# A change to a kernel

A Trainium2 kernel in raw Bass. Each change is traced through the code before it is run; then its result is given, and at the end why.

## The inputs

The reference program's inputs, by name, type and shape:

~~~text
x: float32 [2, 256, 256]
fside_BxSxS_0: float32 [2, 256, 256]
ctx_1024: float32 [2, 4096, 256]
L0_xattn_Wq: float32 [256, 256]
L0_xattn_bq: float32 [256]
L0_xattn_Wk: float32 [256, 256]
L0_xattn_bk: float32 [256]
L0_xattn_Wv: float32 [256, 256]
L0_xattn_bv: float32 [256]
L0_xattn_Wp: float32 [256, 256]
L0_xattn_bp: float32 [256]
L0_attn_q_w: float32 [256, 256]
L0_attn_q_b: float32 [256]
L0_attn_k_w: float32 [256, 256]
L0_attn_k_b: float32 [256]
L0_attn_v_w: float32 [256, 256]
L0_attn_v_b: float32 [256]
L0_attn_o_w: float32 [256, 256]
L0_attn_o_b: float32 [256]
L0_ffn_w1s: float32 [256, 1024]
L0_ffn_w2s: float32 [256, 1024]
L0_ffn_w3s: float32 [1024, 256]
L0_ffn_W1: float32 [8, 256, 1024]
L0_ffn_W2: float32 [8, 256, 1024]
L0_ffn_W3: float32 [8, 1024, 256]
L0_ffn_Wg: float32 [256, 8]
L1_xattn_w_q: float32 [256, 256]
L1_xattn_b_q: float32 [256]
L1_xattn_w_k: float32 [256, 256]
L1_xattn_b_k: float32 [256]
L1_xattn_w_v: float32 [256, 256]
L1_xattn_b_v: float32 [256]
L1_xattn_w_o: float32 [256, 256]
L1_xattn_b_o: float32 [256]
L1_attn_Wqkv: float32 [768, 256]
L1_attn_bqkv: float32 [768]
L1_attn_Wout: float32 [256, 256]
L1_attn_bout: float32 [256]
L1_attn_Wimp: float32 [1, 256]
L1_attn_bimp: float32 [1]
L1_attn_Walpha: float32 [16, 256]
L1_attn_balpha: float32 [16]
L1_attn_spike_threshold: float32 []
L1_attn_log_k: float32 [16]
L1_attn_qk_scale: float32 []
L1_ffn_W_r: float32 [256, 256]
L1_ffn_W_k: float32 [256, 256]
L1_ffn_W_v: float32 [256, 256]
L1_ffn_mu_r: float32 [256]
L1_ffn_mu_k: float32 [256]
L2_xattn_Wq: float32 [256, 256]
L2_xattn_bq: float32 [256]
L2_xattn_Aq: float32 [16, 256]
L2_xattn_Bq: float32 [256, 16]
L2_xattn_Wf: float32 [512, 256]
L2_xattn_bf: float32 [512]
L2_xattn_Af: float32 [16, 256]
L2_xattn_Bf: float32 [512, 16]
L2_xattn_Wp: float32 [256, 256]
L2_xattn_bp: float32 [256]
L2_xattn_Ap: float32 [16, 256]
L2_xattn_Bp: float32 [256, 16]
L2_attn_W_in: float32 [256, 1024]
L2_attn_conv_w: float32 [512, 1, 4]
L2_attn_conv_b: float32 [512]
L2_attn_W_x: float32 [512, 33]
L2_attn_W_dt: float32 [512, 1]
L2_attn_b_dt: float32 [512]
L2_attn_A_log: float32 [16]
L2_attn_D: float32 [512]
L2_attn_W_out: float32 [512, 256]
L2_ffn_Wg: float32 [256, 8]
L2_ffn_W1: float32 [8, 256, 1024]
L2_ffn_b1: float32 [8, 1024]
L2_ffn_W2: float32 [8, 1024, 256]
L2_ffn_b2: float32 [8, 256]
L3_xattn_q_w: float32 [256, 256]
L3_xattn_k_w: float32 [256, 256]
L3_xattn_norm_w: float32 [256]
L3_xattn_gate_w: float32 [256, 256]
L3_xattn_gate_b: float32 [256]
L3_attn_Wq: float32 [256, 512]
L3_attn_Wk: float32 [256, 512]
L3_attn_Wv: float32 [256, 512]
L3_attn_Wo: float32 [512, 256]
L3_ffn_Wq: float32 [256, 256]
L3_ffn_Wk_c: float32 [256, 64]
L3_ffn_Wv_c: float32 [256, 64]
L3_ffn_Wk: float32 [64, 256]
L3_ffn_Wv: float32 [64, 256]
L3_ffn_Wo: float32 [256, 256]
L3_ffn_W_shared_in: float32 [256, 1024]
L3_ffn_W_shared_out: float32 [512, 256]
L3_ffn_W1_shared: float32 [256, 1024]
L3_ffn_W2_experts: float32 [8, 512, 256]
L3_ffn_Wg_gate: float32 [256, 2]
L3_ffn_We_gate: float32 [256, 8]
L3_ffn_group_bias: float32 [2]
L3_ffn_expert_bias: float32 [8]
L3_ffn_norm1_w: float32 [256]
L3_ffn_norm2_w: float32 [256]
~~~

## The kernel

This version passes the check below. Parts that the changes do not touch are left out, as marked.

~~~python
from contextlib import ExitStack, contextmanager
import concourse.bass as bass
import numpy as np
from concourse import mybir
F32 = mybir.dt.float32
ACT = mybir.ActivationFunctionType
ALU = mybir.AluOpType
AX = mybir.AxisListType
P = 128
B = 2
T = 256
C = 256
H = 16
KC = C // P
NT = B * T // P
NTOK = B * T
TB = T // P
S = 4096
ST = S // P
E = 8
FF = 1024
FC = FF // P
MASKED = -1.0e30
BEFORE = {}
def release(nc):
    if id(nc) in BEFORE:
        BEFORE.pop(id(nc)).close()
@contextmanager
def stage(nc, *names):
    es = ExitStack()
    k = nc.next_id()
    sems = [es.enter_context(nc.semaphore(f"{n}_{k}")) for n in names]
    with nc.Block() as block:
        yield (block, *sems)
    nums = [s.num for s in sems]
    run = [nums[0]]
    for n in nums[1:] + [None]:
        if n is None or n != run[-1] + 1:
            nc.gpsimd.sem_clear(range(run[0], run[-1] + 1))
            run = []
        run.append(n)
    release(nc)
    BEFORE[id(nc)] = es
@contextmanager
def turns(nc, n):
    with nc.Fori(0, n) as i:
        yield i
        nc.all_engine_barrier()
class Steps:
    def __init__(self, engine, done):
        self.engine, self.done, self.n = engine, done, 0
    def __call__(self, instruction):
        self.n += 1
        instruction.then_inc(self.done, 1)
        self.engine.wait_ge(self.done, self.n)
class Pool:
    def __init__(self, nc, es, prefix):
        self.nc, self.es, self.prefix = nc, es, prefix
    def sb(self, name, shape, dt=F32):
        return self.es.enter_context(self.nc.sbuf_tensor(f"{self.prefix}_{name}", shape, dt))
    def ps(self, name, shape, dt=F32):
        return self.es.enter_context(self.nc.psum_tensor(f"{self.prefix}_{name}", shape, dt))
@contextmanager
def pool(nc, prefix):
    with ExitStack() as es:
        yield Pool(nc, es, prefix)
def load(nc, pairs, vector=None, pool_engine=None, late=None):
    vector, pool_engine = vector or [], pool_engine or []
    with stage(nc, "loaded_sp", "loaded_act", "dve_done", "pool_done") as (block, loaded_sp, loaded_act, dve_done, pool_done):
        @block.sync
        def _(sp):
            for dst, src in pairs[0::2]:
                sp.dma_start(dst, src).then_inc(loaded_sp, 16)
            if late:
                late[0].start(sp, late[1])
            sp.wait_ge(loaded_sp, 16 * len(pairs[0::2]))
        @block.scalar
        def _(act):
            for dst, src in pairs[1::2]:
                act.dma_start(dst, src).then_inc(loaded_act, 16)
            if pairs[1::2]:
                act.wait_ge(loaded_act, 16 * len(pairs[1::2]))
        @block.vector
        def _(dve):
            for n, one in enumerate(vector):
                one().then_inc(dve_done, 1)
                dve.wait_ge(dve_done, n + 1)
        @block.gpsimd
        def _(gp):
            for n, one in enumerate(pool_engine):
                one().then_inc(pool_done, 1)
                gp.wait_ge(pool_done, n + 1)
def load_ahead(sp, pairs, loaded):
    for dst, src in pairs:
        sp.dma_start(dst, src).then_inc(loaded, 16)
    if pairs:
        sp.wait_ge(loaded, 16 * len(pairs))
def normalize(nc, K, X, xn, xnT, eps, rms=False, w=None):
    with pool(nc, f"nrm{nc.next_id()}") as p:
        stats = p.sb("stats", [P, NT, 6])
        mv = p.sb("mv", [P, NT, 2])
        var = p.sb("var", [P, NT])
        sd = p.sb("sd", [P, NT])
# ... lines 104 to 109 stand in the diff
            def _(dve):
                step = Steps(dve, dve_step)
                for t in range(NT):
                    nc.vector.bn_stats(stats[:, t, :], X[:, t, :]).then_inc(dve_step, 1)
                step.n = NT
                dve.wait_ge(dve_step, step.n)
                for t in range(NT):
                    nc.vector.bn_aggr(mv[:, t, :], stats[:, t, :]).then_inc(dve_step, 1)
                step.n += NT
                dve.wait_ge(dve_step, step.n)
                if rms:
                    step(nc.vector.tensor_tensor(shift[:], mv[:, :, 0], mv[:, :, 0], ALU.mult))
                    step(nc.vector.tensor_tensor(shift[:], shift[:], mv[:, :, 1], ALU.add))
                    nc.vector.tensor_scalar(var[:], shift[:], eps, None, ALU.add).then_inc(var_ready, 1)
                else:
                    nc.vector.tensor_scalar(var[:], mv[:, :, 1], eps, None, ALU.add).then_inc(var_ready, 1)
                dve.wait_ge(sd_ready, 1)
                step(nc.vector.reciprocal(rstd[:], sd[:]))
                for t in range(NT):
                    if rms:
                        step(nc.vector.tensor_scalar(xn[:, t, :], X[:, t, :], rstd[:, t:t + 1], None, ALU.mult))
                        nc.vector.tensor_tensor(xn[:, t, :], xn[:, t, :], w[:, :], ALU.mult).then_inc(rows_ready, 1)
                    else:
                        nc.vector.tensor_scalar(xn[:, t, :], X[:, t, :], mv[:, t, 0:1], rstd[:, t:t + 1],
                                                ALU.subtract, ALU.mult).then_inc(rows_ready, 1)
                if xnT is not None:
                    dve.wait_ge(turned, 1)
                    nc.vector.tensor_copy(xnT[:, 0, :], psT[:, 0, :]).then_inc(stored, 1)
            @block.scalar
            def _(act):
                act.wait_ge(var_ready, 1)
                nc.scalar.activation(sd[:], var[:], ACT.Sqrt).then_inc(sd_ready, 1)
                if xnT is not None:
                    act.wait_ge(turned, 1)
                    nc.scalar.copy(xnT[:, 1, :], psT[:, 1, :]).then_inc(stored, 1)
            @block.tensor
# ... lines 146 to 151 stand in the diff
                        last = nc.tensor.transpose(psT[:, k, t * P:(t + 1) * P], xn[:, t, k * P:(k + 1) * P], K["ident"])
                last.then_inc(turned, 1)
def gemms(nc, K, jobs, ring=4, loads=(), vector=(), scalar=(), await_loads=None):
    with pool(nc, f"gem{nc.next_id()}") as p:
        banks = p.ps("banks", [P, ring, 512])
        turn = [sum(1 for j in jobs[:n] if j[4] == jobs[n][4]) for n in range(len(jobs))]
        with stage(nc, "product_ready", "dve_took", "act_took", "dve_step", "act_step", "loaded") as \
                (block, product_ready, dve_took, act_took, dve_step, act_step, loaded):
            took = {"v": dve_took, "s": act_took}
            def view(n):
                return banks[0:jobs[n][0], n % ring, 0:jobs[n][1]]
            @block.sync
            def _(sp):
                load_ahead(sp, loads, loaded)
                if await_loads:
                    await_loads.wait(sp)
            @block.tensor
            def _(pe):
                for n, (_, _, terms, _, _) in enumerate(jobs):
                    if n >= ring:
                        pe.wait_ge(took[jobs[n - ring][4]], turn[n - ring] + 1)
                    for i, term in enumerate(terms):
                        if term[0] == "turn":
                            _, rows, at = term
                            last = nc.tensor.transpose(view(n)[:, at:at + rows.shape[0]], rows, K["ident"])
                        elif len(term) > 2:
                            lhsT, rhs, at, first, final = term
                            last = nc.tensor.matmul(view(n)[:, at:at + rhs.shape[1]], lhsT, rhs, start=first, stop=final)
                        else:
                            last = nc.tensor.matmul(view(n), *term, start=i == 0, stop=i == len(terms) - 1)
                    last.then_inc(product_ready, 1)
            @block.vector
            def _(dve):
                step = Steps(dve, dve_step)
                for one in vector:
                    step(one())
                for n, job in enumerate(jobs):
                    if job[4] == "v":
                        dve.wait_ge(product_ready, n + 1)
                        job[3](view(n), step).then_inc(dve_took, 1)
            @block.scalar
            def _(act):
                step = Steps(act, act_step)
                for one in scalar:
                    step(one())
                for n, job in enumerate(jobs):
                    if job[4] == "s":
                        act.wait_ge(product_ready, n + 1)
                        job[3](view(n), step).then_inc(act_took, 1)
def vcopy(nc, dst):
    return lambda ps, step: nc.vector.tensor_copy(dst, ps)
def scopy(nc, dst):
    return lambda ps, step: nc.scalar.copy(dst, ps)
def vadd(nc, dst, other):
    return lambda ps, step: nc.vector.tensor_tensor(dst, ps, other, ALU.add)
def vbias(nc, dst, bias):
    return lambda ps, step: nc.vector.tensor_scalar(dst, ps, bias, None, ALU.add)
def sbias(nc, dst, bias):
    return lambda ps, step: nc.scalar.activation(dst, ps, ACT.Identity, bias=bias)
def project_T(W, n_out, xT, evac, engine, cols=NTOK, kc=KC):
    return [(P, cols, [(W[:, k, m * P:(m + 1) * P], xT[:, k, 0:cols]) for k in range(kc)], evac(m), engine)
            for m in range(n_out // P)]
def project_rows(W, n_out, xT, evac, engine, bias=None, tiles=NT, kc=KC, ones=None):
    extra = [(ones, bias)] if bias is not None else []
    return [(P, n_out, [(xT[:, k, t * P:(t + 1) * P], W[:, k, 0:n_out]) for k in range(kc)] + extra, evac(t), engine)
            for t in range(tiles)]
BF16 = mybir.dt.bfloat16
Q_PARTS = (0, 0, 0, 1, 1, 2)
K_PARTS = (0, 1, 2, 0, 1, 0)
D = C // H
STACK = 6 * D
SHIFT = STACK
PLAIN_ROWS = STACK + 3
def store_parts(nc, K, jobs, SLOTS=6, loads=(), kept=(), follow=(), vector=()):
    made = [n for n, job in enumerate(jobs) if isinstance(job[2], list)]
    with pool(nc, f"prt{nc.next_id()}") as p:
        RING = 4
        banks = p.ps("banks", [P, RING, 512])
        keeps = p.ps("keeps", [P, 2, 512])
        left = p.sb("left", [P, 2, 512])
# ... lines 232 to 352 left out
def long_attention(nc, K, items, outs, scale, key_loads, value_loads, blocks=(), blocks_before=None, lead=4):
# ... lines 354 to 365 left out
    with pool(nc, f"sta{nc.next_id()}") as p:
# ... lines 367 to 383 left out
        with stage(nc, "pool_step", "max_product", "score_ready", "max_taken", "max_ready", "max_split", "max_turned", "shifted", "probs_ready",
# ... lines 385 to 428 left out
            def _(pe):
# ... lines 430 to 467 left out
                def turn(h):
# ... lines 469 to 473 left out
                    for c in range(COLS):
                        last = nc.tensor.matmul(psM[SHIFT:SHIFT + 3, c * P:(c + 1) * P], split[:, h % MR, c, :], K["ident16"], start=True, stop=True)
# ... lines 476 to 604 left out
def short_attention(nc, K, q, k, v, attT, scale, mask, HP, next_loads=()):
# ... lines 606 to 620 left out
    with pool(nc, f"sht{nc.next_id()}") as p:
# ... lines 622 to 632 left out
        with stage(nc, "z_cleared", "pool_step", "max_split", "m_ready", "s_ready", "max_taken", "max_turned", "shifted", "probs_ready", "o_ready", "o_copied",
# ... lines 634 to 658 left out
            def _(pe):
# ... lines 660 to 673 left out
                def scores(m, s):
                    if m is not None:
                        if m >= 2:
                            pe.wait_ge(max_taken, m - 1)
                        if mask:
                            for j in range(2):
                                nc.tensor.matmul(psM[:, m % 2, j, 0:W], K["ident16"], K["steps16_q"], start=True, stop=False)
                    if s is not None:
# ... lines 682 to 684 left out
                        if mask:
                            for j in range(2):
                                nc.tensor.matmul(psS[:, j, 0:W], K["ident16"], K["steps16_k"], start=True, stop=False)
# ... lines 688 to 697 left out
                def turn_maxima(g):
# ... lines 699 to 701 left out
                    for t in range(TB):
                        last = nc.tensor.matmul(psT[:, t * P:(t + 1) * P], Z[:, g % 2, t].rearrange("p h d -> p (h d)"), K["ident16"], start=True, stop=True)
# ... lines 704 to 858 left out
def alibi_attention(nc, K, X, arrays, specs, own, ahead):
    with pool(nc, "l0a") as p:
        xn = p.sb("xn", [P, NT, C])
        xnT = p.sb("xnT", [P, KC, NTOK])
# ... lines 863 to 868 left out
        normalize(nc, K, X, xn, xnT, 1e-5)
# ... lines 870 to 959 left out
                    nc.vector.tensor_tensor(parts[:, n % KSLOTS, 2, :], left[:, n % 2, :], parts[:, n % KSLOTS, 1, :], ALU.subtract).then_inc(third_ready, 1)
                def rest(n):
                    dve.wait_ge(first_ready, n + 1)
                    if n >= 2:
                        dve.wait_ge(third_ready, n - 1)
                    nc.vector.scalar_tensor_tensor(out=left[:, n % 2, :], in0=psK[:, n % KRING, :], scalar=bias(n), in1=parts[:, n % KSLOTS, 0, :],
                                                   op0=ALU.add, op1=ALU.subtract).then_inc(rest_ready, 1)
                    if n:
                        third(n - 1)
                def add(v):
                    i = v // 2
                    dve.wait_ge(value_product, v + 1)
                    if v % 2 == 0 and i >= VSLOTS:
                        dve.wait_ge(values_stored[i % VSLOTS], 64 * (i // VSLOTS))
                    for j in range(2):
                        last = nc.vector.tensor_tensor(rows[:, i % VSLOTS, v % 2 * 2 + j, :, 0:D], psV[:, v % VRING, j * C:(j + 1) * C].rearrange("p (h d) -> p h d", h=H),
                                                       w["bv"].rearrange("p (h d) -> p h d", h=H), ALU.add)
                    last.then_inc(added, 1)
                dve.wait_ge(padded, 2)
                for m in range(KC):
                    rest(m)
                for i in range(len(steps)):
                    for m in range(KC):
                        rest(KC + i * KC + m)
                    add(2 * i)
                    add(2 * i + 1)
                third(NK - 1)
            @block.sync
            def _(sp):
                def store_keys(n, dst):
                    sp.wait_ge(third_ready, n + 1)
                    sp.dma_start(dst, parts[:, n % KSLOTS, :, :]).then_inc(keys_stored[n % KSLOTS], 16)
                for dst, src in loads:
                    sp.dma_start(dst, src).then_inc(context_loaded, 16)
                for m in range(KC):
                    store_keys(m, q_jobs[m][1])
                for i, (b, n) in enumerate(steps):
                    for m in range(KC):
                        store_keys(KC + i * KC + m, keys_at(b, m, n * 512, 512))
                    sp.wait_ge(added, 2 * i + 2)
                    for g in range(4):
                        sp.dma_start(scrv[b, g, :, 4 * n:4 * n + 4, :], rows[:, i % VSLOTS, :, 4 * g:4 * g + 4, :].rearrange("p t h d -> p t (h d)")).then_inc(values_stored[i % VSLOTS], 16)
                for i in range(KSLOTS):
                    sp.wait_ge(keys_stored[i], 16 * len(range(i, NK, KSLOTS)))
                for i in range(VSLOTS):
                    sp.wait_ge(values_stored[i], 64 * len(range(i, len(steps), VSLOTS)))
                sp.wait_ge(context_loaded, 16 * len(loads))
def cross_attention(nc, K, X, arrays, specs, own, ahead, name):
    raw = name == "L0_xattn"
    KT = ST + (TB if raw else 0)
    scrq = nc.dram_tensor(f"{name}_queries", (3, C, NTOK), BF16, kind="Internal").ap()
    scrk = nc.dram_tensor(f"{name}_keys", (B, 3, C, KT * P), BF16, kind="Internal").ap()
    scrv = arrays["ctxV"] if raw else nc.dram_tensor(f"{name}_values", (B, 4, P, ST, P), F32, kind="Internal").ap()
    def keys_at(b, k, n, w):
        return scrk[b, :, k * P:(k + 1) * P, n:n + w].rearrange("s p n -> p s n")
    def context(b, k, n):
        return arrays["ctxT"][b, k * P:(k + 1) * P, n:n + 512]
    with pool(nc, name) as p:
        w = Weights(nc, p, name, arrays, specs, now=False)
        attT = p.sb("attT", [P, 4, NTOK])
        qS = p.sb("qS", [PLAIN_ROWS, H, NTOK], BF16)
        side_values = p.sb("side_values", [P, NT, 512]) if raw else None
        kst = [p.sb(f"kst{i}", [PLAIN_ROWS, KT * P], BF16) for i in range(4)]
        V = [p.sb("V0", [P, ST, P])]
        def key_loads(i, cols=slice(0, KT * P)):
            return key_pieces(kst[i % 4], scrk[i // H], i % H, cols)
        def value_loads(g):
            return [(V[g % 3][:], scrv[g // 4, g % 4])]
        query_loads = stack_pieces(qS, scrq, Q_PARTS)
        key_ones = [lambda engine, i=i: engine.memset(kst[i][SHIFT:], 1.0) for i in range(4)]
        def shift_zeros(engine):
            return engine.memset(qS[SHIFT:], 0.0)
        with pool(nc, name + "q") as p1:
            xn = p1.sb("xn", [P, NT, C])
            xnT = p1.sb("xnT", [P, KC, NTOK])
            q_terms = [[(w["q"][:, k, m * P:(m + 1) * P], xnT[:, k, :]) for k in range(KC)] for m in range(KC)]
            q_at = [scrq[:, m * P:(m + 1) * P, :].rearrange("s p n -> p s n") for m in range(KC)]
            if raw:
                sideT = p1.sb("sideT", [P, KC, NTOK])
                first = p1.sb("first", [P, S])
                K["open"]([lambda: shift_zeros(nc.vector), lambda: key_ones[0](nc.vector)], [lambda i=i: key_ones[i](nc.gpsimd) for i in (1, 2, 3)],
                          w.loads + [(sideT[:, k, :], arrays["sideT"][k * P:(k + 1) * P, :]) for k in range(KC)]
                          + [(first[:, n:n + 1024], arrays["ctxT"][0, 0:P, n:n + 1024]) for n in range(0, S, 1024)])
                normalize(nc, K, X, xn, xnT, 1e-5)
                store_parts(nc, K, [(P, 512, first[:, n:n + 512], None, keys_at(0, 0, n, 512)) for n in range(0, S, 512)]
                            + [(P, NTOK, q_terms[m], w["bq"][:, m:m + 1], q_at[m]) for m in range(KC)]
                            + [(P, T, [(w["k"][:, k, m * P:(m + 1) * P], sideT[:, k, b * T:(b + 1) * T]) for k in range(KC)],
                                w["bk"][:, m:m + 1], keys_at(b, m, S, T)) for b in range(B) for m in range(KC)],
                            vector=K["casts"],
                            follow=[(S // 512, key_loads(0, slice(0, S))), (S // 512 + KC, query_loads),
                                    (S // 512 + KC + B * KC, key_loads(0, slice(S, KT * P)))],
                            kept=[([(sideT[:, k, t * P:(t + 1) * P], w["v"][:, k, :]) for k in range(KC)], side_values[:, t, :], w["bv"]) for t in range(NT)])
            else:
                cxT = [p1.sb(f"cxT{b}", [P, KC, S]) for b in range(B)]
                def context_loads(b):
                    return [(cxT[b][:, k, n:n + S // 2], arrays["ctxT"][b, k * P:(k + 1) * P, n:n + S // 2]) for n in (0, S // 2) for k in range(KC)]
                load(nc, w.loads + context_loads(0))
                normalize(nc, K, X, xn, xnT, 1e-5)
                project_context(nc, K, w, list(zip(q_terms, q_at)), cxT, context_loads(1), keys_at, scrv,
                                [lambda: shift_zeros(nc.gpsimd)] + [lambda i=i: key_ones[i](nc.gpsimd) for i in range(4)],
                                query_loads, key_loads(0))
        with pool(nc, name + "a") as p1:
            V += [p1.sb(f"V{i}", [P, ST, P]) for i in (1, 2)]
            def value(b, h, kt):
                if kt >= ST:
                    return side_values[:, b * TB + kt - ST, 32 * h:32 * h + 32]
                return V[(b * H + h) // 4 % 3][:, kt, 32 * (h % 4):32 * (h % 4) + 32]
            items = [LongItem(b * H + h, KT, qS[:, h, b * T:(b + 1) * T], kst[(b * H + h) % 4], lambda kt, b=b, h=h: value(b, h, kt))
                     for b in range(B) for h in range(H)]
            blocks = [(context(b, k, n), keys_at(b, k, n, 512)) for b, k in ((0, 1), (1, 0), (1, 1)) for n in range(0, S, 512)] if raw else []
            long_attention(nc, K, items, [attT[:, g, b * T:(b + 1) * T] for b in range(B) for g in range(4)], 0.25,
                           key_loads, value_loads, blocks, lambda i: i // 8 * 8)
        add_to_residual(nc, K, X, w["o"], attT, 4, w["bo"])
def lora_attention(nc, K, X, arrays, specs, own, ahead):
    with pool(nc, "l2x") as p:
        xn = p.sb("xn", [P, NT, C])
        xnT = p.sb("xnT", [P, KC, NTOK])
        side = p.sb("side", [P, NT, C])
        sideT = p.sb("sideT", [P, KC, NTOK])
        v = p.sb("v", [P, NT, 512])
        attT = p.sb("attT", [P, 4, NTOK])
        q = p.sb("q", [P, 4, NTOK])
        k = p.sb("k", [P, 4, NTOK])
        lowq = p.sb("lowq", [16, NTOK])
        lowf = p.sb("lowf", [16, NTOK])
        lowp = p.sb("lowp", [16, NTOK])
        w = Weights(nc, p, "L2_xattn", arrays, specs,
                    [(side[:, t, :], arrays["ctx"][t // TB, (t % TB) * P:(t % TB + 1) * P, :]) for t in range(NT)])
        normalize(nc, K, X, xn, xnT, 1e-5)
        gemms(nc, K, turn_all(K, side, NT, C, lambda k, t0: vcopy(nc, sideT[:, k, :]), "v"))
        def low(dst, A, xT, kc):
            return (16, NTOK, [(A[:, k, :], xT[:, k, :]) for k in range(kc)],
                    lambda ps, step: nc.scalar.mul(dst[:], ps, 1.0 / 16.0), "s")
        gemms(nc, K, [low(lowq, w["Aq"], xnT, KC), low(lowf, w["Af"], sideT, KC)])
        gemms(nc, K, heads_T(nc, w["q"], w["bq"], xnT, q, extra=lambda m: (w["Bq"][:, 0, m * P:(m + 1) * P], lowq[:]))
              + heads_T(nc, w["k"], w["bk"], sideT, k, extra=lambda m: (w["Bk"][:, 0, m * P:(m + 1) * P], lowf[:]))
              + [(P, 512, [(sideT[:, k, t * P:(t + 1) * P], w["v"][:, k, :]) for k in range(KC)]
                  + [(lowf[:, t * P:(t + 1) * P], w["Bv"][:, 0, :])], vadd(nc, v[:, t, :], w["bv"]), "v")
                 for t in range(NT)])
        short_attention(nc, K, q, k, v, attT, 0.25, True, 32, ahead)
        gemms(nc, K, [low(lowp, w["Ap"], attT, 4)])
        gemms(nc, K, [(P, C, [(attT[:, k, t * P:(t + 1) * P], w["o"][:, k, :]) for k in range(4)]
                       + [(lowp[:, t * P:(t + 1) * P], w["Bp"][:, 0, :]), (K["ones"][0:1, :], w["bo"])],
                       vadd(nc, X[:, t, :], X[:, t, :]), "v") for t in range(NT)])
def complex_attention(nc, K, X, arrays, specs, own, ahead):
    with pool(nc, "l3a") as p:
        w = Weights(nc, p, "L3_attn", arrays, specs)
        xn = p.sb("xn", [P, NT, C])
        xnT = p.sb("xnT", [P, KC, NTOK])
        q = p.sb("q", [P, 4, NTOK])
        k = p.sb("k", [P, 4, NTOK])
        v = p.sb("v", [P, NT, 1024])
        attT = p.sb("attT", [P, 8, NTOK])
        normalize(nc, K, X, xn, xnT, 1e-5)
        gemms(nc, K, heads_T(nc, w["q"], None, xnT, q) + heads_T(nc, w["k"], None, xnT, k)
              + [(P, 512, [(xnT[:, k, t * P:(t + 1) * P], w["v"][:, k, n * 512:(n + 1) * 512]) for k in range(KC)],
                  vadd(nc, v[:, t, n * 512:(n + 1) * 512], w["bv"][:, n * 512:(n + 1) * 512]), "v")
                 for t in range(NT) for n in range(2)])
        short_attention(nc, K, q, k, v, attT, 0.25, True, 64, ahead)
        gemms(nc, K, project_rows(w["o"], C, attT, lambda t: vadd(nc, X[:, t, :], X[:, t, :]), "v", kc=8))
def channel_mix(nc, K, X, arrays, specs, own, ahead):
    with pool(nc, "l1f") as p:
        w = own or Weights(nc, p, "L1_ffn", arrays, specs)
        xn = p.sb("xn", [P, NT, C])
        xnT = p.sb("xnT", [P, KC, NTOK])
        prev = p.sb("prev", [P, KC, NTOK])
        xr = p.sb("xr", [P, KC, NTOK])
# ... lines 1127 to 1132 left out
        normalize(nc, K, X, xn, xnT, 1e-5)
# ... lines 1134 to 1173 left out
def routed_geglu(nc, K, X, arrays, specs, own, ahead):
    SLOTS = NT + E - 1
    RING = 3
    with pool(nc, "l0f") as p:
        xn = p.sb("xn", [P, NT, C])
        xnT = p.sb("xnT", [P, KC, NTOK])
# ... lines 1180 to 1211 left out
        normalize(nc, K, X, xn, xnT, 1e-5)
        gemms(nc, K, project_rows(w["gate"], E, xnT, lambda t: vcopy(nc, logits[:, t, :]), "v"))
        with pool(nc, "exp") as p2:
# ... lines 1215 to 1219 left out
            with stage(nc, "dve_step", "cleared", "chosen_ready", "counts_ready", "spots_ready", "spread", "spread_copied", "index_ready",
# ... lines 1221 to 1238 left out
                def _(pe):
# ... lines 1240 to 1266 left out
                    def gather(s):
# ... lines 1268 to 1270 left out
                        for k in range(KC):
                            for t in range(NT):
                                last = nc.tensor.matmul(psX[:, k * P:(k + 1) * P], xn[:, t, k * P:(k + 1) * P], place[:, t, :], start=t == 0, stop=t == NT - 1)
# ... lines 1274 to 1425 left out
def hyperbolic_attention(nc, K, X, arrays, specs, own, ahead):
    NQ = 2 * H
    NAMES = ("qE", "kE", "qH", "kH")
    with pool(nc, "l1a") as p:
# ... lines 1430 to 1436 left out
        with pool(nc, "l1b") as p1:
            xn = p1.sb("xn", [P, NT, C])
            xnT = p1.sb("xnT", [P, KC, NTOK])
# ... lines 1440 to 1452 left out
            normalize(nc, K, X, xn, xnT, 1e-5)
# ... lines 1454 to 1527 left out
def hyperbolic_softmax(nc, K, turned, coef, spikes, v, attT, ahead):
# ... lines 1529 to 1538 left out
    with pool(nc, "hyp") as p:
# ... lines 1540 to 1555 left out
        with stage(nc, "spikes_spread", "spikes_copied", "hyper_ready", "reach_ready", "root_in", "root_ready", "sum_ready", "log_ready", "square_ready",
# ... lines 1557 to 1565 left out
            def _(pe):
# ... lines 1567 to 1579 left out
                def scores(k):
                    slot_free("plain", k)
                    for j in range(2):
                        nc.tensor.matmul(pair("plain", k)[:, j, :], K["ident16"], K["steps16_q"], start=True, stop=False)
# ... lines 1584 to 1722 left out
def pooled_attention(nc, K, X, arrays, specs, own, ahead):
    NKT = TB + ST
    with pool(nc, "l3x") as p:
        xn = p.sb("xn", [P, NT, C])
# ... lines 1727 to 1737 left out
        with pool(nc, "l3y") as p1:
            w = Weights(nc, p1, "L3_xattn", arrays, specs, late=(K["sp_loads"], turned_loads(0) + context_loads(0)))
            xnT = p1.sb("xnT", [P, KC, NTOK])
            q1 = p1.sb("q1", [P, KC, NTOK])
            normalize(nc, K, X, xn, xnT, 1e-5)
            normalize(nc, K, xn, zn, znT, 1e-6, rms=True, w=w["norm_w"])
# ... lines 1744 to 1747 left out
        pooled_softmax(nc, K, X, xn, q2, alpha, zn, znT, cx, cxT, context_loads(1), turned_loads(1), NKT)
def pooled_softmax(nc, K, X, xn, q2, alpha, zn, znT, cx, cxT, next_loads, turned_loads, NKT):
# ... lines 1750 to 1762 left out
        return sum(1 for kind, _, u in order[:n + 1] if by_dve(kind, u) == dve)
    with pool(nc, "l3z") as p:
# ... lines 1765 to 1772 left out
        with stage(nc, "next_loaded", "turned_loaded", "unit_ready", "dve_took", "act_took", "top_step", "top_ready", "exp_ready", "h_ready",
# ... lines 1774 to 1842 left out
            def _(dve):
                tops_done = Steps(dve, top_step)
                blend = Steps(dve, blend_step)
                for n, (kind, i, u) in enumerate(order):
# ... lines 1847 to 1864 left out
                    if kind == "probs" and u == PU - 1:
# ... lines 1866 to 1869 left out
                        blend(nc.vector.scalar_tensor_tensor(out=h, in0=psH[:, i % 2, 0:C], scalar=one, in1=xn[:, i, :], op0=ALU.mult, op1=ALU.subtract))
                        blend(nc.vector.tensor_tensor(h, h, alpha[:, i, :], ALU.mult))
                        blend(nc.vector.tensor_tensor(h, h, xn[:, i, :], ALU.add))
                        nc.vector.tensor_tensor(X[:, i, :], X[:, i, :], h, ALU.add).then_inc(blended, 1)
                dve.wait_ge(blended, NT)
def state_space(nc, K, X, arrays, specs, own, ahead):
# ... lines 1876 to 1878 left out
    with pool(nc, "l2s") as p:
        w = own or Weights(nc, p, "L2_attn", arrays, specs)
        xn = p.sb("xn", [P, NT, C])
        xnT = p.sb("xnT", [P, KC, NTOK])
# ... lines 1883 to 1892 left out
        normalize(nc, K, X, xn, xnT, 1e-5)
# ... lines 1894 to 1999 left out
def expert_choice(nc, K, X, arrays, specs, own, ahead):
    RING = 3
    with pool(nc, "l2f") as p:
        xn = p.sb("xn", [P, NT, C])
        xnT = p.sb("xnT", [P, KC, NTOK])
# ... lines 2005 to 2022 left out
        normalize(nc, K, X, xn, xnT, 1e-5)
        gemms(nc, K, project_rows(w["gate"], E, xnT, lambda t: (lambda ps, step: nc.scalar.activation(score[:, :, t], ps, ACT.Sigmoid)), "s"))
        with pool(nc, "l2e") as p2:
# ... lines 2026 to 2031 left out
            with stage(nc, "spread", "spread_copied", "counted", "ranked", "placed", "scaled_ready", "gathered", "gathered_copied", "turned", "turned_copied",
# ... lines 2033 to 2045 left out
                def _(pe):
# ... lines 2047 to 2052 left out
                    def gather(e):
                        pe.wait_ge(placed, e + 1)
                        for k in range(KC):
                            for t in range(NT):
                                last = nc.tensor.matmul(psX[:, k, :], xn[:, t, k * P:(k + 1) * P], place[:, t, :], start=t == 0, stop=t == NT - 1)
# ... lines 2058 to 2139 left out
                            nc.vector.scalar_tensor_tensor(out=junk[:, 2 * t + 1, :], in0=scores[:, e % 2, :], scalar=score[:, e, t:t + 1], in1=w["before"][:, t, :],
                                                           op0=ALU.is_equal, op1=ALU.mult, accum_out=same[:, e, t:t + 1]).then_inc(counted, 1)
# ... lines 2142 to 2178 left out
def rope_and_groups(nc, K, X, arrays, specs, own, ahead):
    HID = 512
    HC = HID // P
    with pool(nc, "l3f") as p:
        w = own or Weights(nc, p, "L3_ffn", arrays, specs)
        we = Weights(nc, p, "L3_ffn_experts", arrays, specs, now=False)
        xn = p.sb("xn", [P, NT, C])
# ... lines 2186 to 2188 left out
        with pool(nc, "l3g") as p1:
            xnT = p1.sb("xnT", [P, KC, NTOK])
# ... lines 2191 to 2199 left out
            normalize(nc, K, X, xn, xnT, 1e-5)
# ... lines 2201 to 2219 left out
            gemms(nc, K, project_rows(w["o"], C, attT, lambda t: vadd(nc, s1[:, t, :], xn[:, t, :]), "v", kc=4))
        normalize(nc, K, s1, x1, x1T, 1e-6, rms=True, w=w["norm1_w"])
# ... lines 2222 to 2239 left out
        normalize(nc, K, acc, s1, None, 1e-6, rms=True, w=w["norm2_w"])
# ... lines 2241 to 2305 left out
def build(nc, x, out, arrays, specs, layers=None):
    with nc.semaphore("sp_loads") as sp_loads, nc.semaphore("pool_loads") as pool_loads, ExitStack() as fetches, pool(nc, "top") as p:
        X = p.sb("X", [P, NT, C])
        const = Weights(nc, p, "consts", arrays, specs, now=False)
        K = {k: const[k] for k in specs["consts"]}
# ... lines 2311 to 2314 left out
        ident16 = p.sb("ident16", [P, P], BF16)
        K["ident16"] = ident16[:]
        mask16 = p.sb("mask16", [P, TB * T], BF16)
        steps16 = p.sb("steps16", [P, 2, 3 * P], BF16)
        K["mask16_q"], K["steps16_q"], K["steps16_k"] = mask16[:], steps16[:, 0, :], steps16[:, 1, :]
        K["casts"] = [lambda: nc.vector.tensor_copy(ident16[:], K["ident"]),
# ... lines 2321 to 2342 left out
def pad_heads(w, d=16, fill=0.0):
# ... lines 2344 to 2346 left out
    out[..., d] = fill
# ... lines 2348 to 2383 left out
    for _ in range(3):
# ... lines 2385 to 2404 left out
def layouts(i):
    cos, sin = rotary_tables()
    zero = np.zeros
    return {
        "consts": constants(),
        "L0_attn": {
# ... lines 2411 to 2414 left out
            "bv": everywhere(pad_heads(i["L0_attn_v_b"], fill=1.0)), "bo": row(i["L0_attn_o_b"]),
        },
        "L0_xattn": {
            "q": chunks(dimension_first(i["L0_xattn_Wq"])), "k": chunks(i["L0_xattn_Wk"]), "v": chunks(pad_heads(i["L0_xattn_Wv"])), "o": chunks(pad_heads(i["L0_xattn_Wp"].T).T),
            "bq": column(dimension_first(row(i["L0_xattn_bq"]))), "bk": column(i["L0_xattn_bk"]), "bv": everywhere(pad_heads(i["L0_xattn_bv"], fill=1.0)), "bo": row(i["L0_xattn_bp"]),
# ... lines 2420 to 2430 left out
        "L1_attn": {
            "qk": chunks(i["L1_attn_Wqkv"][:2 * C].T), "v": chunks(pad_heads(i["L1_attn_Wqkv"][2 * C:].T)), "o": chunks(pad_heads(i["L1_attn_Wout"]).T),
            "gates": chunks(np.concatenate([i["L1_attn_Walpha"], i["L1_attn_Wimp"]]).T),
            "bqk": everywhere(i["L1_attn_bqkv"][:2 * C]), "bv": everywhere(pad_heads(i["L1_attn_bqkv"][2 * C:], fill=1.0)), "bo": row(i["L1_attn_bout"]),
# ... lines 2435 to 2452 left out
        "L3_ffn": {
# ... lines 2454 to 2457 left out
            "bv": everywhere(pad_heads(zero(256, np.float32), fill=1.0)), "cos": cos, "sin": sin, "spread": spread_heads(),
# ... lines 2459 to 2470 left out
        "L2_xattn": {
# ... lines 2472 to 2474 left out
            "bv": everywhere(pad_heads(i["L2_xattn_bf"][C:], fill=1.0)), "bo": row(i["L2_xattn_bp"]),
# ... lines 2476 to 2503 left out
def big_arrays(i):
    return {
        "x": i["x"], "ctx": i["ctx_1024"], "ctxT": i["ctx_1024"].transpose(0, 2, 1), "ctxQ": i["ctx_1024"].reshape(B, P, ST, C).transpose(0, 3, 2, 1).reshape(B, C, S), "sideT": i["fside_BxSxS_0"].reshape(NTOK, C).T,
        "ctxV": pad_heads(i["ctx_1024"], fill=1.0).reshape(B, ST, P, 4, P).transpose(0, 3, 2, 1, 4),
# ... lines 2508 to 2523 left out
~~~

## The check

Each version is built for the chip and then run in the instruction-level simulator with its race detector on. The run must end, and the outputs must be finite and agree with the reference within bounds. A version can fail by a data race, a semaphore race, a deadlock, NaN or inf, wrong values, a read of memory that it has not written, or a refusal by the build. The simulator fills memory that was never written with NaN and refuses most reads of bytes that still belong to an earlier tile. The race detector takes semaphore waits and drains, with what follows from them, as order. Queue order serves between TensorE's matmuls and transposes, except in the row-tile case below; on another engine it does not order a compute instruction's write after an earlier compute instruction's read, whatever the distance. It also counts as data races, when nothing orders them, two engines on one PSUM bank and 32-partition quadrant, reads included; two matmuls from different row tiles of one tiling mode into one bank and quadrant; and two Pool instructions in which different Q7 cores both read or both write the same 16 partitions, the cores being counted from each operand's start partition. A wait on an engine's compute instruction covers its earlier compute instructions. Most reads of SBUF or PSUM bytes last written under another tensor's name are refused, padding included.

## Change 1, to the kernel above

~~~diff
--- before.py
+++ after.py
@@ -104,6 +104,7 @@
         rstd = p.sb("rstd", [P, NT])
         shift = p.sb("shift", [P, NT])
         psT = p.ps("psT", [P, KC, 512])
+        psI = p.ps("psI", [P, 512])
         with stage(nc, "dve_step", "var_ready", "sd_ready", "rows_ready", "turned", "stored") as \
                 (block, dve_step, var_ready, sd_ready, rows_ready, turned, stored):
             @block.vector
@@ -146,6 +147,8 @@
             def _(pe):
                 if xnT is None:
                     return
+                for _ in range(10):
+                    nc.tensor.matmul(psI[:], K["ident16"], K["mask16_q"], start=True, stop=True)
                 for t in range(NT):
                     pe.wait_ge(rows_ready, t + 1)
                     for k in range(KC):
~~~

### Trace

1. The diff, hunk by hunk.
 - Hunk 1 adds `psI = p.ps("psI", [P, 512])` to the pool of `normalize`. It is fp32, 2 KiB per partition, one PSUM bank, beside `psT` `[P, KC, 512]` with two banks.
 - Hunk 2 adds, in the PE body after the `xnT is None` return, ten matmuls into `psI[:]` with lhsT `K["ident16"]` and rhs `K["mask16_q"]`. They have `start=True, stop=True`, and no wait or increment.

2. Are the operands legal? `ident16` is `[P, P]` BF16 and `mask16` is `[P, TB * T]` = `[128, 512]` BF16. Both are in SBUF with K = 128, M = 128, N = 512. The output is 512 fp32, exactly one bank. The Trainium skill's PSUM page allows one matmul output of up to one bank, so shape, memory and dtype fit.

3. Is there PSUM room? `normalize` goes from two banks to three of eight. The visible callers (`cross_attention`, `lora_attention`, `complex_attention`) hold no PSUM tensor open around the call. Some callers have lines left out, but nothing printed shows five or more banks held by them. No refusal can be derived here.

4. Do the ten writes collide with another engine or with `psT`? `psI` has its own bank. The vector body reads `psT[:, 0, :]`, the scalar body `psT[:, 1, :]`, and neither names `psI`. All ten are full-array matmuls from one row tile, so queue order serves among them. Each sets `start=True`, which clears bits only in the bank of `psI`. The accumulation state of `psT` is untouched.

5. Do the waits still count correctly? The added matmuls increment nothing. The transposes wait on `rows_ready` 1, 2, 3, 4 for t = 0..3, and `last.then_inc(turned, 1)` still hangs on the last transpose. `turned` reaches 1, both readers go on, and the tail is as before. No deadlock or semaphore race comes from this hunk.

6. Who writes the bytes of `K["ident16"]` and `K["mask16_q"]` before the first read? `build` allocates `ident16` and `mask16` in the top pool, which writes nothing. The writer is the list `K["casts"] = [lambda: nc.vector.tensor_copy(ident16[:], K["ident"]), ...`, whose lambdas issue their instructions only when called. The transposes in `normalize` used `K["ident"]`, the fp32 array, so before this change `normalize` did not need the casts.

7. Where are the lambdas called? The printed use is in `cross_attention` with `raw` true, in `store_parts(..., vector=K["casts"], ...)`. In that branch the order is:
 - `K["open"]([lambda: shift_zeros(nc.vector), lambda: key_ones[0](nc.vector)], [...], w.loads + ...)`;
 - `normalize(nc, K, X, xn, xnT, 1e-5)`;
 - `store_parts(...)` with the casts.
 The vector list given to `K["open"]` holds one zero memset and one ones memset, no cast. The body of `K["open"]` is in lines left out, but its list and the separate handing of `K["casts"]` to `store_parts` show the casts placed after the opening.

8. Could an earlier layer have run the casts already? `L0_xattn` is the branch that calls `K["open"]`, which takes this layer's first loads and memsets. The name and the handing over of the casts right after point to the first layer of the run. The layer order itself is in lines left out. Were another layer earlier, it would need its own opening and casts, and none is printed.

9. Following the first call: `K["open"]` ends and the `normalize` block starts. `xnT` is not None, so PE passes the return. Matmul 0 reads `ident16` (32 KiB in all) and `mask16` with no wait. No instruction has written either one. The casts come one block later, on the vector engine in `store_parts`. All ten matmuls, first to last, read the same unwritten bytes. No schedule helps, since the blocks are consecutive and the writer is in a later one.

10. Would unused output excuse the read? `psI` is never read, so final values would be untouched. The check, however, counts a read of memory not written as a failure on its own. The fill is NaN, so the product in `psI` would also be NaN, a second face of the same fault.

11. Later calls, for example in `lora_attention` and `complex_attention`, come after the casts, and block ends order the vector writes before PE's reads. Only the first call is faulty.

12. Weighing: banks, shapes, counts and collisions close. The early read of `ident16` and `mask16_q` in the first `normalize` stays open and holds on every schedule, given that `L0_xattn` opens the run. The forecast is a stop at the first added matmul for reading never-written SBUF; being reported as NaN on the way is the lesser alternative.

Verdict before the run: it reads memory that it has not written, or goes out of bounds (chance of passing: 8 in 100).

### Result

The version read memory that it had not written, or went out of bounds.

~~~text
RuntimeError: Attempt to read data for sbuf tensor top_ident16 (id: 8) accessed memory that's uninitialized
~~~

## Trying a fix

Steps 6 to 9 found this fault: `top_ident16` is `K["ident16"]`, the lhsT of the added matmul, and `mask16_q` shares it. One repair takes operands written before the block; `K["ident"]` and `X` serve, since `normalize` already reads both, without moving casts whose sources are partly left out.

~~~diff
--- before.py
+++ after.py
@@ -149,5 +149,5 @@
                     return
                 for _ in range(10):
-                    nc.tensor.matmul(psI[:], K["ident16"], K["mask16_q"], start=True, stop=True)
+                    nc.tensor.matmul(psI[:, 0:C], K["ident"], X[:, 0, :], start=True, stop=True)
                 for t in range(NT):
                     pe.wait_ge(rows_ready, t + 1)
~~~

The vector body reads `X` at once with no wait, so it is written before the block; `K["ident"]` likely is too, by the same opening. Both are fp32, and `[P, 256]` fits `psI`. Nothing in the block writes either operand. The risk is that `K["ident"]` became visible to PE only through `rows_ready`, which block ends make unlikely. The first run stopped in the simulator, so the third bank had already been allocated. Chance of passing: 91 in 100.

The patched version passed the check.

The pass confirms that `K["ident"]` and `X` are written before the first call and that the third bank fits; the patched version was not run on a chip. The patch cures the fault and keeps ten matmuls in every call with an `xnT`, but gives up the BF16 operands and half of the 512 columns. That `mask16_q` "shares" the fault rests on left-out cast entries: the message names only `top_ident16`.

## Why change 1 failed

Memory must be written before a matmul reads it, whether or not the result is used; the stated check gives that rule. Before the change, `normalize` kept it because its transposes take `K["ident"]` and its vector body takes `X`.

On a chip the code suggests no wrong output (not run): `psI` is never read, and by the Trainium skill's PSUM page a `start=True` matmul clears only bits of its own bank and overwrites its output. Only the checker objects.

The trace in hindsight. The forecast was right, and by the true cause. Step 7 decided it: the printed vector list of `K["open"]` holds no cast, and `K["casts"]` goes to the later `store_parts`. Step 8 inferred that `L0_xattn` comes before any other cast from a name and from left-out lines; the message fits this but names no call. Step 3 left the PSUM room open because callers have lines left out; the patched version keeps `psI`, so three banks fit at every call that was run. For step 11, which held later calls sound, the patched version shows nothing, since it reads neither cast tile there. That `mask16` was also unwritten in step 9 rests on left-out entries of the cast list; the message names `ident16` alone.

To carry over. When a shared helper gains a read of a constant that deferred lambdas fill, find where those lambdas are called and check the helper's earliest call against that place, even if the result of the read is discarded.
